# A change to a kernel

A Trainium2 kernel in raw Bass. Each change is traced through the code before it is run; then its result is given, and at the end why.

## The reference

~~~python
import numpy as np
import jax
import jax.numpy as jnp
def _softmax(x, axis=-1):
    return jax.nn.softmax(x, axis=axis)
def _gelu(x):
    return jax.nn.gelu(x, approximate=True)
def _silu(x):
    return jax.nn.silu(x)
def _sigmoid(x):
    return jax.nn.sigmoid(x)
def _layernorm(x, axis=-1, eps=1e-05):
    m = jnp.mean(x, axis=axis, keepdims=True)
    v = jnp.var(x, axis=axis, keepdims=True)
    return (x - m) / jnp.sqrt(v + eps)
def _scatter_add(tgt, idx, src, axis=0):
    return tgt.at[idx].add(src)
def _segment_sum(src, seg, n):
    return jax.ops.segment_sum(src, seg, n)
kernel_name = 'mk_cond_resid_d2_seqx_r4_352840'
def setup_inputs(seed: int=0):
    np.random.seed(seed)
    _w = jnp.asarray
    def _rec_inputs():
        import jax
        import jax.numpy as jnp
        _rk = jax.random.key(seed)
        x = 8.748e-05 + 1 * jax.random.normal(jax.random.fold_in(_rk, 1), (4, 512, 512), jnp.float32)
        _lenS = 512 - jax.random.randint(jax.random.fold_in(_rk, 7), (4,), 0, max(1, 512 // 4) + 1, jnp.int32)
        _lenS2 = 512 - jax.random.randint(jax.random.fold_in(_rk, 8), (4,), 0, max(1, 512 // 4) + 1, jnp.int32)
        fside_BxSx1_0 = -0.00499425 + 1.0058 * jax.random.normal(jax.random.fold_in(_rk, 11), (4, 512, 1), jnp.float32)
        cond_2048 = 0.00513981 + 1.0024 * jax.random.normal(jax.random.fold_in(_rk, 12), (4, 512), jnp.float32)
        return (x, fside_BxSx1_0, cond_2048)
    x, fside_BxSx1_0, cond_2048 = _rec_inputs()
    def _L0_cond_setup():
        import jax, jax.numpy as jnp
        import numpy as np
        G, N, K = (16, 512, 5120)
        key = jax.random.key(seed)
        k1, k2, k3 = jax.random.split(key, 3)
        return {'emb_s': jax.random.normal(k1, (G, N, 1), dtype=jnp.float32), 'emb_t': jax.random.normal(k2, (G, 1, N), dtype=jnp.float32), 'attention_weights': jax.random.normal(k3, (G, N, N), dtype=jnp.float32), 'k': K}
    _L0_cond_all = _L0_cond_setup()
    _L0_cond_in = {k: v for k, v in _L0_cond_all.items() if k in ()}
    del _L0_cond_all
    def _L1_cond_setup():
        import jax, jax.numpy as jnp
        import numpy as np
        DIM = 512
        H = 16
        DH = 128
        INNER = H * DH
        MLP = 4 * DIM
        B, T = (2, 512)
        EPS = 1e-06
        def _ln(x):
            mu = jnp.mean(x, axis=-1, keepdims=True)
            var = jnp.var(x, axis=-1, keepdims=True)
            return (x - mu) * jax.lax.rsqrt(var + EPS)
        key = jax.random.key(seed)
        ks = jax.random.split(key, 12)
        s = 0.02
        return {'x': jax.random.normal(ks[0], (B, T, DIM), jnp.float32), 'timestep_embed': jax.random.normal(ks[1], (B, DIM), jnp.float32), 'ada_w': jax.random.normal(ks[2], (DIM, 6 * DIM), jnp.float32) * s, 'ada_b': jnp.zeros((6 * DIM,), jnp.float32), 'qkv_w': jax.random.normal(ks[3], (DIM, 3 * INNER), jnp.float32) * s, 'qkv_b': jnp.zeros((3 * INNER,), jnp.float32), 'out_w': jax.random.normal(ks[4], (INNER, DIM), jnp.float32) * s, 'out_b': jnp.zeros((DIM,), jnp.float32), 'ffn_w1': jax.random.normal(ks[5], (DIM, MLP), jnp.float32) * s, 'ffn_b1': jnp.zeros((MLP,), jnp.float32), 'ffn_w2': jax.random.normal(ks[6], (MLP, DIM), jnp.float32) * s, 'ffn_b2': jnp.zeros((DIM,), jnp.float32)}
    _L1_cond_all = _L1_cond_setup()
    _L1_cond_in = {k: v for k, v in _L1_cond_all.items() if k in ('ada_w', 'ada_b', 'qkv_w', 'qkv_b', 'out_w', 'out_b', 'ffn_w1', 'ffn_b1', 'ffn_w2', 'ffn_b2')}
    del _L1_cond_all
    return {'x': x, 'fside_BxSx1_0': fside_BxSx1_0, 'cond_2048': cond_2048, 'L1_cond_ada_w': _L1_cond_in['ada_w'], 'L1_cond_ada_b': _L1_cond_in['ada_b'], 'L1_cond_qkv_w': _L1_cond_in['qkv_w'], 'L1_cond_qkv_b': _L1_cond_in['qkv_b'], 'L1_cond_out_w': _L1_cond_in['out_w'], 'L1_cond_out_b': _L1_cond_in['out_b'], 'L1_cond_ffn_w1': _L1_cond_in['ffn_w1'], 'L1_cond_ffn_b1': _L1_cond_in['ffn_b1'], 'L1_cond_ffn_w2': _L1_cond_in['ffn_w2'], 'L1_cond_ffn_b2': _L1_cond_in['ffn_b2']}
def reference(x, fside_BxSx1_0, cond_2048, L1_cond_ada_w, L1_cond_ada_b, L1_cond_qkv_w, L1_cond_qkv_b, L1_cond_out_w, L1_cond_out_b, L1_cond_ffn_w1, L1_cond_ffn_b1, L1_cond_ffn_w2, L1_cond_ffn_b2):
    import jax
    import jax.numpy as jnp
    def _L0_cond_ref(emb_s, emb_t, attention_weights, k):
        import jax, jax.numpy as jnp
        import numpy as np
        G, N, K = (16, 512, 5120)
        g, n = (emb_s.shape[0], emb_s.shape[1])
        adj = emb_s * emb_t
        att = jax.nn.softmax(attention_weights, axis=-1) * (1.0 / np.sqrt(n).astype(np.float32))
        adj = adj * att
        diag = jnp.arange(n)
        adj = adj.at[:, diag, diag].set(-jnp.inf)
        flat = adj.reshape(g, n * n)
        _, idx = jax.lax.top_k(flat, k)
        rows = jnp.arange(g)[:, None]
        out = jnp.zeros((g, n * n), dtype=adj.dtype).at[rows, idx].set(1.0)
        return out.reshape(g, n, n)
    def _L1_cond_ref(x, timestep_embed, ada_w, ada_b, qkv_w, qkv_b, out_w, out_b, ffn_w1, ffn_b1, ffn_w2, ffn_b2):
        import jax, jax.numpy as jnp
        import numpy as np
        DIM = 512
        H = 16
        DH = 128
        INNER = H * DH
        MLP = 4 * DIM
        B, T = (2, 512)
        EPS = 1e-06
        def _ln(x):
            mu = jnp.mean(x, axis=-1, keepdims=True)
            var = jnp.var(x, axis=-1, keepdims=True)
            return (x - mu) * jax.lax.rsqrt(var + EPS)
        Bc, Tc, D = x.shape
        ada = (timestep_embed @ ada_w + ada_b)[:, None, :]
        shift1, scale1, gate1, shift2, scale2, gate2 = jnp.split(ada, 6, axis=-1)
        x1 = _ln(x) * (1.0 + scale1) + shift1
        qkv = (x1 @ qkv_w + qkv_b).reshape(Bc, Tc, 3, H, DH)
        q, k, v = (qkv[:, :, 0], qkv[:, :, 1], qkv[:, :, 2])
        scale = DH ** (-0.5)
        attn = jnp.einsum('bthd,bshd->bhts', q, k) * scale
        attn = jax.nn.softmax(attn, axis=-1)
        attn_out = jnp.einsum('bhts,bshd->bthd', attn, v).reshape(Bc, Tc, INNER)
        attn_out = attn_out @ out_w + out_b
        x = x + gate1 * attn_out
        x2 = _ln(x) * (1.0 + scale2) + shift2
        h = jax.nn.gelu(x2 @ ffn_w1 + ffn_b1, approximate=False)
        x = x + gate2 * (h @ ffn_w2 + ffn_b2)
        return x
    x = x + _L0_cond_ref(fside_BxSx1_0, cond_2048[:, None, :], x, 5120)
    x = x + _L1_cond_ref(x, cond_2048, L1_cond_ada_w, L1_cond_ada_b, L1_cond_qkv_w, L1_cond_qkv_b, L1_cond_out_w, L1_cond_out_b, L1_cond_ffn_w1, L1_cond_ffn_b1, L1_cond_ffn_w2, L1_cond_ffn_b2)
    return x
_drawn_inputs = setup_inputs
def setup_inputs(seed=0):
    import zlib
    import numpy as np
    out = dict(_drawn_inputs(seed))
    spreads = {'L1_cond_ada_b': (0.0, 0.363),
     'L1_cond_qkv_b': (0.0, 0.385),
     'L1_cond_out_b': (0.0, 0.359),
     'L1_cond_ffn_b1': (0.0, 0.672),
     'L1_cond_ffn_b2': (0.0, 0.361)}
    factors = {}
    for name, (base, spread) in spreads.items():
        noise = np.random.default_rng([zlib.crc32(name.encode()), seed]).standard_normal(out[name].shape)
        drawn = base * np.exp(spread * noise) if base else spread * noise
        out[name] = jnp.asarray(drawn.astype(out[name].dtype))
    for name, factor in factors.items():
        out[name] = (out[name] * factor).astype(out[name].dtype)
    return out
~~~

## The kernel

This version passes the check below. Parts that the changes do not touch are left out, as marked.

~~~python
from contextlib import ExitStack
import numpy as np
import concourse.bass as bass
from concourse import mybir
F32 = mybir.dt.float32
F32R = mybir.dt.float32r
I32 = mybir.dt.int32
U16 = mybir.dt.uint16
BF16 = mybir.dt.bfloat16
F16 = mybir.dt.float16
ALU = mybir.AluOpType
ACT = mybir.ActivationFunctionType
AX = mybir.AxisListType
P = 128
B, T, D = 4, 512, 512
H, DH = 16, 128
F = 2048
KTOP = 5120
EPS = 1e-6
SCALE = DH ** -0.5
C = D // P
NT = T // P
KC = F // P
HALF = 1024
QUAD = 4
NHALF = 48
NQKV = 24
NUNIT = 12
STEPS = 32
# ... lines 30 to 35 stand in the diff
for _name, _n in (("bq", H), ("bk", H), ("bv", H), ("ob", C), ("b1", KC), ("b2", C),
                  ("ada_b", 6 * C), ("s", B * NT), ("cond", C * B)):
    COLS[_name] = (_at, _at + _n)
# ... lines 39 to 52 stand in the diff
    for q in range(QUAD):
        for j in range(2):
            place[v_half(q, j)] = (0, j)
    for h in range(H):
        place[qk_half(h)] = (1, h % 2)
    for n in range(NQKV, NHALF):
        place[n] = ((n - NQKV) // 2 % 2, n % 2)
# ... lines 60 to 62 left out
def qk_half(h):
    if h < 2:
        return 2 + h
    if h < 14:
        return 4 + 6 * ((h - 2) // 4) + 2 + (h - 2) % 4
    return 22 + h - 14
PLACE = places()
def block_kernel(nc, x, cond, weights, ada_w, cols, out):
    ctx = ExitStack()
    with ctx:
        here = [(nc.sbuf_base + 31) // 32 * 32]
        def at(name, shape, dt, offset):
            return nc.alloc_sbuf_tensor_at(name, shape, dt, offset=offset)
        def room(nbytes):
            offset = here[0]
            here[0] += (nbytes + 31) // 32 * 32
            assert here[0] <= nc.sbuf_usable_end, here[0]
            return offset
        def new(name, shape, dt):
            n = 4 if dt in (F32, F32R, I32) else 2
            for s in shape[1:]:
# ... lines 84 to 105 stand in the diff
        eqm = at("eqm", [P, NT * T], BF16, pt_at + NT * T * 4)
        gtm = at("gtm", [P, NT * T], BF16, pt_at + NT * T * 6)
        v_at = room(2 * 2 * NT * T * 4)
        v = at("v", [P, 2, 2, NT, QUAD * DH], F32R, v_at)
        yT = at("yT", [P, C, T], F32, v_at)
        z = at("z", [P, NT, D], F32, v_at + 8192)
# ... lines 112 to 117 stand in the diff
        halves = new("halves", [P, P], F16)
        before = new("before", [P, P], F16)
        ada = new("ada", [P, 6 * C, B], F32)
        ada1 = new("ada1", [P, 2 * C], F32)
        ada2 = new("ada2", [P, 4 * C], F32)
        scur = new("scur", [P, NT], F32)
        rowmax = new("rowmax", [P, NT], F32)
        nbias = new("nbias", [P, NT], F32)
        nxmax = new("nxmax", [P, NT], F32)
        rowsum = new("rowsum", [P, NT], F32)
        rinv = new("rinv", [P, NT], F32)
        stats = new("stats", [P, NT, 2, 6], F32)
        meanvar = new("meanvar", [P, NT, 2], F32)
        var = new("var", [P, NT], F32)
        std = new("std", [P, NT], F32)
        rstd = new("rstd", [P, NT], F32)
        newt = new("newt", [P, NT], F32)
        cand = new("cand", [P, 1], F32)
        ncand = new("ncand", [P, 1], F32)
        bit = new("bit", [P, 1], F32)
        nhbit = new("nhbit", [P, 1], F32)
        step_up = new("step_up", [P, 1], F32)
        found = new("found", [P, 1], F32)
        cnt_v = new("cnt_v", [P, 1], F16)
        cnt_s = new("cnt_s", [P, 1], F16)
        n_gt = new("n_gt", [P, 1], F16)
        n_eq = new("n_eq", [P, 1], F16)
        need = new("need", [P, 1], F32)
        rank0 = new("rank0", [P, 1], F32)
# ... lines 147 to 156 stand in the diff
        ada_done = sem("ada_done")
        q_done, k_done, v_done, pv_done = sem("q_done"), sem("k_done"), sem("v_done"), sem("pv_done")
        q_hi, k_hi, v_hi, o_hi = sem("q_hi"), sem("k_hi"), sem("v_hi"), sem("o_hi")
        q_lo, k_lo, v_lo, o_lo = sem("q_lo"), sem("k_lo"), sem("v_lo"), sem("o_lo")
        scores, nbias_ready, exp_done, prob_ready = (sem("scores"), sem("nbias_ready"),
                                                     sem("exp_done"), sem("prob_ready"))
        pt_done, pt_hi, pt_lo = sem("pt_done"), sem("pt_hi"), sem("pt_lo")
        y_done, y_gated, y_back = sem("y_done"), sem("y_gated"), sem("y_back")
        var_ready, std_ready, z_ready = sem("var_ready"), sem("std_ready"), sem("z_ready")
        zt_done, xt_hi, xt_lo = sem("zt_done"), sem("xt_hi"), sem("xt_lo")
        f_done, g_done, h_hi, h_lo = sem("f_done"), sem("g_done"), sem("h_hi"), sem("h_lo")
        y2_done, y2_gated, y2_back, out_ready = (sem("y2_done"), sem("y2_gated"), sem("y2_back"),
                                                 sem("out_ready"))
        xmax_ready, xexp_done, adj_ready, diag_done = (sem("xmax_ready"), sem("xexp_done"),
                                                       sem("adj_ready"), sem("diag_done"))
# ... lines 172 to 177 stand in the diff
        STORE_CREDIT = 16
        Y2_CREDIT = C
        block = ctx.enter_context(nc.Block())
        x_seq = x.rearrange("b (p i) d -> b p (i d)", p=P)
        out_seq = out.rearrange("b (p i) d -> b p (i d)", p=P)
        def seq(view, b):
            return view[b] if isinstance(b, int) else view[bass.ds(b, 1)].rearrange("a p n -> (a p) n")
        def wait_apart(eng, signal, value):
            eng.wait_ge(signal, value)
            eng.sem_inc(waits_met, 1)
        def w_wait(eng, b, n):
            eng.wait_ge(w_ready, b * NHALF + (n + 1 + W_CREDIT))
        @block.sync
        def _(sp):
            pairs = weights.rearrange("(m s) p n -> m s p n", s=2)
            def load_halves(b, lo, hi):
                with sp.Fori(lo // 2, hi // 2) as m:
                    for slot in range(2):
                        wait_apart(sp, w_ready, b * NHALF + m * 2 + (slot + W_CREDIT - 1))
# ... lines 197 to 205 stand in the diff
                    .then_inc(out_stored, 16)
            def sequence(b, first=False, last=False):
                load_halves(b, 0, 4)
                if not first:
                    store(b - 1)
                load_halves(b, 4, 8)
# ... lines 212 to 220 stand in the diff
            sequence(0, first=True)
            with sp.Fori(1, B - 1) as b:
# ... lines 223 to 225 left out
            sp.wait_ge(out_stored, 16 * B + STORE_CREDIT)
        @block.gpsimd
        def _(pool):
# ... lines 229 to 238 left out
            def clear_diagonal(t):
                wait_apart(pool, adj_ready, t + 1)
                nc.gpsimd.affine_select(out=adj[:, :, :], in_=adj[:, :, :], compare_op=ALU.not_equal,
                                        fill=minus_inf, base=0, pattern=[[-1, NT], [1, T]],
                                        channel_multiplier=-NT).then_inc(diag_done, 1)
            def split_lo(b, n):
                region, half = PLACE[n]
                span = slice(half * HALF, (half + 1) * HALF)
                pool.wait_ge(w_hi, b * NHALF + (n + 1))
                nc.gpsimd.tensor_tensor(w[:, region, 1, span], wraw[:, n % 2, :],
                                        w[:, region, 0, span].bitcast(F32), ALU.subtract)\
# ... lines 250 to 256 stand in the diff
            with pool.Fori(0, B - 1) as b:
                sequence(b)
            sequence(B - 1, last=True)
        @block.scalar
        def _(act_e):
# ... lines 262 to 279 stand in the diff
                                         bias=shift[:, c:c + 1], scale=scale1[:, c:c + 1]).then_inc(xt_hi, 1)
            def split_hi(b, n, freed, count):
                region, half = PLACE[n]
                act_e.wait_ge(freed, count)
                act_e.wait_ge(raw_in[n % 2], b * (16 * NHALF // 2) + 16 * (n // 2 + 1))
# ... lines 285 to 323 left out
            def head(b, h, last):
                for i in range(NT):
                    act_e.wait_ge(nbias_ready, b * (H * NT) + (h * NT + i + 1))
                    nc.scalar.activation(prob[:, i, :], bank[i][:, :], ACT.Exp, bias=nbias[:, i:i + 1],
                                         scale=SCALE, accum_out=rowsum[:, i:i + 1]).then_inc(exp_done, 1)
                if h + 1 < H:
                    qk_part(b, h + 1)
                if h + 2 < H:
                    split_qk(b, h + 2)
                elif h == 14:
                    split_unit(b, 1)
# ... lines 335 to 346 stand in the diff
                nc.scalar.activation(act[:, 0, h, :], bank[6][:, :], ACT.Identity, bias=col("bv", h))\
                    .then_inc(o_hi, 1)
            def sequence(b, last=False):
                split_qk(b, 0)
                split_qk(b, 1)
                for idx in range(QUAD):
                    v_part(b, idx)
                split_v(b, 1)
# ... lines 355 to 362 stand in the diff
                        topk_count(b + 1, step + 1)
                split_unit(b, 2)
                for u in range(1, 4):
# ... lines 366 to 372 stand in the diff
                    if f >= 4:
                        act_e.wait_ge(h_lo, b * KC + (f - 3))
                    nc.scalar.activation(tmp[:, f % 4, :], bank[4 + f % 4][:, :], ACT.Gelu,
                                         bias=col("b1", f)).then_inc(g_done, 1)
                    nc.scalar.activation(act[:, 0, f, :], bank[4 + f % 4][:, :], ACT.Gelu,
                                         bias=col("b1", f)).then_inc(h_hi, 1)
                    if f % 4 == 3:
                        split_unit(b, 4 + f // 4 + 2)
                for u in range(4):
                    for r in range(4):
# ... lines 383 to 398 stand in the diff
        @block.vector
        def _(dve):
            V = nc.vector
# ... lines 402 to 408 stand in the diff
                V.memset(bit[:, :], TOP_BIT)
                V.memset(nhbit[:, :], -TOP_BIT / 2)
                V.memset(ncand[:, :], 0.5 - TOP_BIT).then_inc(cand_ready, 1)
                dve.drain()
# ... lines 413 to 419 stand in the diff
            def topk_softmax(t):
                dve.wait_ge(xexp_done, t + 1)
                V.reciprocal(rinv[:, :], rowsum[:, :])
                dve.drain()
                for i in range(NT):
                    V.tensor_scalar(adj[:, i, :], adj[:, i, :], rinv[:, i:i + 1], float(np.float32(T ** -0.5)),
                                    ALU.mult, ALU.mult)
            def topk_adj(t):
                dve.drain()
                dve.wait_ge(tb_in, t * 16 + 16)
                for i in range(NT):
# ... lines 431 to 447 stand in the diff
                dve.drain()
                if step % LEVEL != LEVEL - 1:
# ... lines 450 to 456 stand in the diff
                if step < LEVEL:
                    V.tensor_scalar(low[:, :], keys16[:, :, 1], found[:, :], float(1 << 17),
                                    ALU.subtract, ALU.mult)
                    dve.drain()
                    V.tensor_tensor(low[:, :], low[:, :], keys16[:, :, 0], ALU.add)
                    dve.drain()
                    start_level(t, step + 1)
                else:
                    with nc.allow_low_precision(reason=EXACT):
                        V.tensor_scalar(eqm[:, :], low[:, :], found[:, :], None, op0=ALU.is_equal, op1=ALU.add,
                                        accum_out=n_eq[:, :])
                        V.tensor_scalar(gtm[:, :], low[:, :], found[:, :], None, op0=ALU.is_gt, op1=ALU.add,
# ... lines 469 to 476 stand in the diff
                V.scalar_tensor_tensor(eqm[:, :], rank, need[:, :], eqm[:, :], ALU.is_le, ALU.mult)
# ... lines 478 to 485 stand in the diff
                for i in range(NT):
                    V.bn_stats(stats[:, i, part, :], src[:, i, lo:hi])
            def normalise(k, src, parts):
                dve.drain()
                for i in range(NT):
                    V.bn_aggr(meanvar[:, i, :], stats[:, i, 0:parts, :].rearrange("p a s -> p (a s)"))
                dve.drain()
                V.tensor_scalar(var[:, :], meanvar[:, :, 1], EPS, None, ALU.add).then_inc(var_ready, 1)
                dve.wait_ge(std_ready, k + 1)
                V.reciprocal(rstd[:, :], std[:, :])
                dve.drain()
                V.tensor_tensor(newt[:, :], rstd[:, :], rstd[:, :], ALU.mult)
                dve.drain()
                V.tensor_tensor(newt[:, :], newt[:, :], var[:, :], ALU.mult)
                dve.drain()
                V.tensor_scalar(newt[:, :], newt[:, :], -0.5, 1.5, ALU.mult, ALU.add)
                dve.drain()
                V.tensor_tensor(rstd[:, :], rstd[:, :], newt[:, :], ALU.mult)
                dve.drain()
                for i in range(NT):
                    V.tensor_scalar(z[:, i, :], src[:, i, :], meanvar[:, i, 0:1], rstd[:, i:i + 1],
                                    ALU.subtract, ALU.mult).then_inc(z_ready, 1)
# ... lines 508 to 515 left out
            def v_part(b, idx):
                dve.wait_ge(v_hi, b * H + (idx + 1))
                bk = bank[4 + idx] if idx < 4 else bank[7]
                V.tensor_tensor(v[:, (idx // 4) % 2, 1, idx % 4, :], bk[:, :],
                                v[:, (idx // 4) % 2, 0, idx % 4, :].bitcast(F32), ALU.subtract).then_inc(v_lo, 1)
            def biased_lo(dst, src, bias, hi):
                return V.scalar_tensor_tensor(dst, src, bias, hi.bitcast(F32), ALU.add, ALU.subtract)
            def qk_part(b, h):
                dve.wait_ge(q_hi, b * H + (h + 1))
# ... lines 525 to 530 stand in the diff
                    if i < NT:
                        dve.wait_ge(scores, b * (H * NT) + (tile + i + 1))
                        V.reduce_max(rowmax[:, i:i + 1], bank[i][:, :], AX.X)
                    if i:
                        dve.wait_ge(exp_done, b * (H * NT) + (tile + i))
                        V.reciprocal(rinv[:, i - 1:i], rowsum[:, i - 1:i])
                    dve.drain()
                    if i < NT:
                        V.tensor_scalar(nbias[:, i:i + 1], rowmax[:, i:i + 1], -SCALE, None, ALU.mult)\
                            .then_inc(nbias_ready, 1)
                    if i:
                        V.tensor_scalar(prob[:, i - 1, :], prob[:, i - 1, :], rinv[:, i - 1:i], None, ALU.mult)\
# ... lines 543 to 562 stand in the diff
                                ALU.add, ALU.mult).then_inc(gated, 1)
# ... lines 564 to 567 left out
            def sequence(b, last=False):
                src = ada[:, 2 * C:6 * C, b] if isinstance(b, int) else \
                    ada[:, 2 * C:6 * C, bass.ds(b, 1)].rearrange("p c a -> p (c a)")
                V.tensor_copy(ada2[:, :], src)
                for idx in range(QUAD):
# ... lines 573 to 583 stand in the diff
                def attn_gate(u):
                    gate(y_done, y_gated, b, u, "ob", ada2[:, 0:C])
                def mlp_gate(u):
                    gate(y2_done, y2_gated, b, u, "b2", ada2[:, 3 * C:4 * C])
                def add_back(back, base, u):
                    dve.wait_ge(back, b * C + (u + 1))
                    part = slice(u * P, (u + 1) * P)
                    return V.tensor_tensor(x2[:, :, part], base[:, :, part],
                                           bank[u][:, :].rearrange("p (i j) -> p i j", i=NT), ALU.add)
                attn_gate(0)
                for u in range(1, 4):
                    for r in range(4):
                        step_at(("out", u, r))
                        if u > 1 and r == 0:
# ... lines 598 to 606 stand in the diff
                normalise(b * 2 + 1, x2, 2)
                modulate(b * 2 + 1, ada2[:, C:2 * C], ada2[:, 2 * C:3 * C])
# ... lines 609 to 616 left out
                for u in range(4):
                    for r in range(4):
# ... lines 619 to 633 stand in the diff
            def next_modulation(t):
                src = ada[:, 0:2 * C, t] if isinstance(t, int) else \
                    ada[:, 0:2 * C, bass.ds(t, 1)].rearrange("p c a -> p (c a)")
                V.tensor_copy(ada1[:, :], src)
            dve.wait_ge(small_in, 16)
# ... lines 639 to 646 stand in the diff
            ada_b = small[:, COLS["ada_b"][0]:COLS["ada_b"][1]]
            V.tensor_tensor(ada[:, :, :], bank[0][:, 0:6 * C * B].rearrange("p (m b) -> p m b", b=B),
                            ada_b.unsqueeze(2).to_broadcast([P, 6 * C, B]), ALU.add)
            dve.drain()
# ... lines 651 to 653 left out
            dve.drain()
# ... lines 655 to 664 left out
        def _(pe):
# ... lines 666 to 668 left out
                return pe.matmul(dst, w_lo_ap, x_hi_ap, start=False, stop=last)
# ... lines 670 to 682 stand in the diff
                for c in range(C):
                    for i in range(NT):
                        ins = pe.transpose(bank[c][:, i * P:(i + 1) * P], z[:, i, c * P:(c + 1) * P], ident[:, :])
                    ins.then_inc(zt_done, 1)
# ... lines 687 to 707 left out
            def qk_proj(b, h):
                w_wait(pe, b, qk_half(h))
                for which, bk, done in ((0, bank[4], q_done), (1, bank[5], k_done)):
                    if h == 0:
                        pe.wait_ge(v_lo, b * H + (which + 1))
                    for c in range(C):
                        part = slice((h % 2) * HALF + c * 2 * P + which * P, (h % 2) * HALF + c * 2 * P + which * P + P)
# ... lines 715 to 727 stand in the diff
                    wide(b, "out", 0, 0, 12, y_done)
                pe.wait_ge(prob_ready, b * (H * NT) + (h * NT + NT))
                for j in range(NT):
                    for i in range(NT):
# ... lines 732 to 737 stand in the diff
                q, m = h // QUAD, h % QUAD
                if m == 0:
                    pe.wait_ge(v_lo, b * H + 4 * (q + 1))
                pe.wait_ge(o_lo, b * H + (h + 1))
                for j in range(NT):
                    pe.wait_ge(pt_lo, b * (H * NT) + (h * NT + j + 1))
                    part = slice(m * P, (m + 1) * P)
                    ins = mm3(bank[6][:, :], v[:, q % 2, 0, j, part], v[:, q % 2, 1, j, part],
                              probT[:, 0, j, :], probT[:, 1, j, :], j == 0, j == NT - 1)
                ins.then_inc(pv_done, 1)
# ... lines 748 to 752 left out
            def wide(b, phase, u, lo, hi, done):
                unit = (0 if phase == "out" else 8) + u
                for kc in range(lo, hi):
# ... lines 756 to 766 left out
                    if kc == KC - 1:
                        ins.then_inc(done, 1)
            def between(b, place, last):
                if last:
                    return
                if place in SLOTS:
                    take_total(b + 1, SLOTS[place])
# ... lines 774 to 779 stand in the diff
                    unit = 4 + f // 4
                    part = slice(c * T + (f % 4) * P, c * T + (f % 4 + 1) * P)
                    return mm3(bank[4 + f % 4][:, :], w[:, unit % 2, 0, part], w[:, unit % 2, 1, part],
                               xT[:, 0, c, :], xT[:, 1, c, :], c == 0, c == C - 1)
                for c in range(C):
                    if c % 2 == 0:
                        w_wait(pe, b, NQKV + 8 + c // 2)
# ... lines 787 to 792 left out
                for f in range(4, KC):
                    if f % 4 == 0:
                        w_wait(pe, b, NQKV + 2 * (4 + f // 4) + 1)
# ... lines 796 to 798 left out
                    ins.then_inc(f_done, 1)
                    between(b, ("mlp_in", f // 4, f % 4), last)
            def sequence(b, last=False):
# ... lines 802 to 808 stand in the diff
                    for r in range(4):
# ... lines 810 to 816 left out
                mlp_in(b, last)
# ... lines 818 to 824 stand in the diff
                    pe.wait_ge(xt_lo, b * (2 * C) + 3 * C)
                transpose_back(b, 3, y2_gated, y2_back)
# ... lines 827 to 850 left out
    halves = np.empty((NHALF, P, HALF), qkv_w.dtype)
    for h in range(H):
        one = np.concatenate([q[:, :, h * DH:(h + 1) * DH], q[:, :, n + h * DH:n + (h + 1) * DH]], axis=2)
        halves[qk_half(h)] = pack(one)
    for g in range(H // QUAD):
        one = pack(q[:, :, 2 * n + g * QUAD * DH:2 * n + (g + 1) * QUAD * DH])
        halves[v_half(g, 0)], halves[v_half(g, 1)] = one[:, :HALF], one[:, HALF:]
# ... lines 858 to 888 left out
~~~

## The check

Each version is built for the chip and then run in the instruction-level simulator with its race detector on. The run must end, and the outputs must be finite and agree with the reference within bounds. A version can fail by a data race, a semaphore race, a deadlock, NaN or inf, wrong values, a read of memory that it has not written, or a refusal by the build. The simulator fills memory that was never written with NaN and refuses most reads of bytes that still belong to an earlier tile.

## Change 1, to the kernel above

~~~diff
--- before.py
+++ after.py
@@ -30,6 +30,8 @@
 LEVEL = 16
 NCOUNT = T * T // P // 2
 EXACT = "counts up to 2048 are exact in float16"
+FIRST_TOTAL = 5
+HEAD_STEPS = H - 1 - FIRST_TOTAL
 TOP_BIT = float(1 << (LEVEL - 1))
 COLS = {}
 _at = 0
@@ -39,14 +41,14 @@
     _at += _n
 NCOLS = _at
 def bisection_slots():
-    places = [("out", u, r) for u in range(1, 4) for r in range(4)][1:]
-    places += [("mlp_in", u, r) for u in range(4) for r in range(4)][3:]
+    places = [("out", u, r) for u in range(1, 4) for r in range(4)][1:-1]
+    places += [("mlp_in", u, r) for u in range(4) for r in range(4) if (u or r == 3) and (u == 0 or r)]
     places += [("mlp_out", u, r) for u in range(4) for r in range(4)]
-    del places[LEVEL]
-    return {place: step for step, place in enumerate(places[:STEPS])}
+    del places[LEVEL - HEAD_STEPS]
+    return {place: HEAD_STEPS + n for n, place in enumerate(places[:STEPS - HEAD_STEPS])}
 SLOTS = bisection_slots()
-RANK_SLOT = ("mlp_out", 2, 2)
-LN1_SLOT = ("mlp_out", 3, 3)
+RANK_SLOT = ("mlp_out", 1, 0)
+LN1_SLOT = ("mlp_out", 3, 1)
 ADA_STEP = 8
 def places():
     place = {}
@@ -84,22 +86,20 @@
                 n *= s
             return at(name, shape, dt, room(n))
         xm = new("xm", [P, NT, D], F32)
-        xn = new("xn", [P, NT, D], F32)
-        xt_at = room(2 * C * T * 4)
-        xT = at("xT", [P, 2, C, T], F32R, xt_at)
-        adj = at("adj", [P, NT, T], F32, xt_at)
-        adj_bits = adj[:, :, :].rearrange("p i d -> p (i d)").bitcast(I32)
-        flip = at("flip", [P, NT * T], I32, xt_at + NT * T * 4)
+        adj = new("adj", [P, NT, D], F32)
+        rank = adj[:, :, :].rearrange("p i d -> p (i d)")
+        keys = rank.bitcast(I32)
+        keys16 = rank.bitcast(U16).rearrange("p (n s) -> p n s", s=2)
+        xT = new("xT", [P, 2, C, T], F32R)
         wraw = new("wraw", [P, 2, HALF], F32)
         w = new("w", [P, 2, 2, 2 * HALF], F32R)
         qk = new("qk", [P, 2, 2, T], F32R)
         act_at = room(2 * KC * T * 4)
         act = at("act", [P, 2, KC, T], F32R, act_at)
         adaw = at("adaw", [P, C, 6 * D], F32, act_at)
-        prob = new("prob", [P, NT, T], F32)
-        rank = prob[:, :, :].rearrange("p i d -> p (i d)")
-        keys = rank.bitcast(I32)
-        keys16 = rank.bitcast(U16).rearrange("p (n s) -> p n s", s=2)
+        prob_at = room(NT * T * 4)
+        prob = at("prob", [P, NT, T], F32, prob_at)
+        xr = at("xr", [P, NT, D], F32, prob_at)
         pt_at = room(2 * NT * T * 4)
         probT = at("probT", [P, 2, NT, T], F32R, pt_at)
         low = at("low", [P, NT * T], F32, pt_at)
@@ -112,6 +112,9 @@
         x2 = at("x2", [P, NT, D], F32, v_at + 16384)
         tmp = at("tmp", [P, 4, T], F32, v_at + 24576)
         tb = new("tb", [P, T], F32)
+        flip = tb[:, :].bitcast(I32)
+        passed_v = tb[:, :].bitcast(BF16)
+        passed_s = new("passed_s", [P, NCOUNT], BF16)
         small = new("small", [P, NCOLS], F32)
         ident = new("ident", [P, P], F32)
         ones = new("ones", [P, P], F16)
@@ -147,10 +150,12 @@
         def col(name, i):
             return small[:, COLS[name][0] + i:COLS[name][0] + i + 1]
         bank = [ctx.enter_context(nc.psum_tensor(f"bank{i}", [P, 512], F32)) for i in range(8)]
-        total = bank[3]
+        def total(step):
+            return bank[7 if step < HEAD_STEPS else 3]
         def sem(name):
             return ctx.enter_context(nc.semaphore(name))
         small_in, ada_in, xn_in, tb_in = sem("small_in"), sem("ada_in"), sem("xn_in"), sem("tb_in")
+        xr_in = sem("xr_in")
         raw_in = [sem("raw_in0"), sem("raw_in1")]
         ident_zero, consts_ready = sem("ident_zero"), sem("consts_ready")
         w_hi, w_ready = sem("w_hi"), sem("w_ready")
@@ -172,6 +177,7 @@
         cand_ready, counted_v, counted_s, total_ready = (sem("cand_ready"), sem("counted_v"),
                                                          sem("counted_s"), sem("total_ready"))
         ties_counted, ranks_ready, xm_ready = sem("ties_counted"), sem("ranks_ready"), sem("xm_ready")
+        y2_added = sem("y2_added")
         out_stored = sem("out_stored")
         waits_met = sem("waits_met")
         W_CREDIT = 2
@@ -197,9 +203,11 @@
                         src = pairs[bass.ds(m, 1), slot].rearrange("a p n -> (a p) n")
                         sp.dma_start(wraw[:, slot, :], src).then_inc(raw_in[slot], 16)
             def load_x(b):
-                sp.dma_start(xn[:, :, :].rearrange("p i d -> p (i d)"), seq(x_seq, b)).then_inc(xn_in, 16)
+                sp.dma_start(rank, seq(x_seq, b)).then_inc(xn_in, 16)
                 row = cond[b:b + 1, :] if isinstance(b, int) else cond[bass.ds(b, 1), :]
                 sp.dma_start(tb[:, :], row.to_broadcast([P, T])).then_inc(tb_in, 16)
+            def load_x_again(b):
+                sp.dma_start(xr[:, :, :].rearrange("p i d -> p (i d)"), seq(x_seq, b)).then_inc(xr_in, 16)
             def store(b):
                 wait_apart(sp, out_ready, b + 1)
                 sp.dma_start(seq(out_seq, b), x2[:, :, :].rearrange("p i d -> p (i d)"))\
@@ -212,9 +220,14 @@
                 if not last:
                     wait_apart(sp, xm_ready, b + 1)
                     load_x(b + 1)
-                load_halves(b, 8, NHALF)
+                load_halves(b, 8, NQKV + 6)
+                if not last:
+                    wait_apart(sp, pt_done, b * (H * NT) + H * NT)
+                    load_x_again(b + 1)
+                load_halves(b, NQKV + 6, NHALF)
             sp.sem_inc(out_stored, STORE_CREDIT)
             load_x(0)
+            load_x_again(0)
             sp.dma_start(small[:, :], cols).then_inc(small_in, 16)
             for c in range(C):
                 sp.dma_start(adaw[:, c, :], ada_w[c * P:(c + 1) * P, :]).then_inc(ada_in, 16)
@@ -250,7 +263,7 @@
                     .then_inc(w_ready, 1)
             def sequence(b, last=False):
                 for n in range(NHALF):
-                    if n == NQKV + 4 and not last:
+                    if n == qk_half(5) and not last:
                         clear_diagonal(b + 1)
                     split_lo(b, n)
             clear_diagonal(0)
@@ -262,18 +275,19 @@
             def topk_exp(t):
                 act_e.wait_ge(xmax_ready, t + 1)
                 for i in range(NT):
-                    ins = nc.scalar.activation(adj[:, i, :], xn[:, i, :], ACT.Exp, bias=nxmax[:, i:i + 1],
+                    ins = nc.scalar.activation(adj[:, i, :], adj[:, i, :], ACT.Exp, bias=nxmax[:, i:i + 1],
                                                accum_out=rowsum[:, i:i + 1])
                 ins.then_inc(xexp_done, 1)
             def topk_count(t, step):
                 src = keys16[:, NCOUNT:, 1] if step < LEVEL else low[:, NCOUNT:]
                 act_e.wait_ge(cand_ready, t * STEPS + (step + 1))
                 with nc.allow_low_precision(reason=EXACT):
-                    nc.scalar.activation(gtm[:, 0:NCOUNT], src, ACT.Sign, bias=ncand[:, :],
+                    nc.scalar.activation(passed_s[:, :], src, ACT.Sign, bias=ncand[:, :],
                                          accum_out=cnt_s[:, :]).then_inc(counted_s, 1)
-            def ln(k, shift, scale1):
+            def ln_root(k):
                 act_e.wait_ge(var_ready, k + 1)
                 nc.scalar.activation(std[:, :], var[:, :], ACT.Sqrt).then_inc(std_ready, 1)
+            def ln_hi(k, shift, scale1):
                 for c in range(C):
                     act_e.wait_ge(zt_done, k * C + (c + 1))
                     nc.scalar.activation(xT[:, 0, c, :], bank[c][:, :], ACT.Identity,
@@ -335,12 +349,14 @@
                 for j in range(NT):
                     act_e.wait_ge(pt_done, b * (H * NT) + (h * NT + j + 1))
                     nc.scalar.copy(probT[:, 0, j, :], bank[j][:, :]).then_inc(pt_hi, 1)
-                if h == H - 2 and not last:
-                    topk_exp(b + 1)
                 if h + QUAD < H:
                     v_part(b, h + QUAD)
                     if h in (3, 7):
                         split_v(b, h // QUAD + 2)
+                if h == 1 and not last:
+                    topk_exp(b + 1)
+                if FIRST_TOTAL <= h + 1 < H and not last:
+                    topk_count(b + 1, h + 1 - FIRST_TOTAL)
                 if h == 13:
                     split_unit(b, 0)
                 act_e.wait_ge(pv_done, b * H + (h + 1))
@@ -355,8 +371,6 @@
                 qk_part(b, 0)
                 for h in range(H):
                     head(b, h, last)
-                if not last:
-                    topk_count(b + 1, 0)
                 def next_count(place):
                     step = SLOTS.get(place)
                     if not last and step is not None and step + 1 < STEPS:
@@ -366,7 +380,8 @@
                     for r in range(4):
                         next_count(("out", u, r))
                     split_unit(b, u + 2)
-                ln(b * 2 + 1, ada2[:, C:2 * C], ada2[:, 2 * C:3 * C])
+                ln_root(b * 2 + 1)
+                ln_hi(b * 2 + 1, ada2[:, C:2 * C], ada2[:, 2 * C:3 * C])
                 for f in range(KC):
                     next_count(("mlp_in", f // 4, f % 4))
                     act_e.wait_ge(f_done, b * KC + (f + 1))
@@ -383,16 +398,19 @@
                         next_count(("mlp_out", u, r))
                     if u < 2:
                         split_unit(b, 8 + u + 2)
+                        if u == 1 and not last:
+                            ln_root(b * 2 + 2)
                     elif u == 2 and not last:
                         split_v(b + 1, 0)
                 if not last:
-                    ln(b * 2 + 2, ada1[:, 0:C], ada1[:, C:2 * C])
+                    ln_hi(b * 2 + 2, ada1[:, 0:C], ada1[:, C:2 * C])
             act_e.wait_ge(small_in, 16)
             topk_exp(0)
             for step in range(STEPS):
                 topk_count(0, step)
             split_v(0, 0)
-            ln(0, ada1[:, 0:C], ada1[:, C:2 * C])
+            ln_root(0)
+            ln_hi(0, ada1[:, 0:C], ada1[:, C:2 * C])
             with act_e.Fori(0, B - 1) as b:
                 sequence(b)
             sequence(B - 1, last=True)
@@ -402,7 +420,7 @@
             def count(t, step):
                 src = keys16[:, :NCOUNT, 1] if step < LEVEL else low[:, :NCOUNT]
                 with nc.allow_low_precision(reason=EXACT):
-                    V.tensor_scalar(eqm[:, 0:NCOUNT], src, cand[:, :], None, op0=ALU.is_ge, op1=ALU.add,
+                    V.tensor_scalar(passed_v, src, cand[:, :], None, op0=ALU.is_ge, op1=ALU.add,
                                     accum_out=cnt_v[:, :]).then_inc(counted_v, 1)
             def start_level(t, step):
                 V.memset(cand[:, :], TOP_BIT)
@@ -413,7 +431,7 @@
                 count(t, step)
             def topk_rowmax(t):
                 dve.wait_ge(xn_in, t * 16 + 16)
-                V.tensor_reduce(nxmax[:, :], xn[:, :, :], AX.X, ALU.max, negate=True).then_inc(xmax_ready, 1)
+                V.tensor_reduce(nxmax[:, :], adj[:, :, :], AX.X, ALU.max, negate=True).then_inc(xmax_ready, 1)
                 src = small[:, COLS["s"][0]:COLS["s"][1]].rearrange("p (b i) -> p b i", b=B)
                 V.tensor_copy(scur[:, :], src[:, t, :] if isinstance(t, int) else
                               src[:, bass.ds(t, 1), :].rearrange("p a i -> p (a i)"))
@@ -431,17 +449,22 @@
                     ins = V.scalar_tensor_tensor(adj[:, i, :], tb[:, :], scur[:, i:i + 1], adj[:, i, :],
                                                  ALU.mult, ALU.mult)
                 ins.then_inc(adj_ready, 1)
-            def topk_flip(t):
-                dve.wait_ge(diag_done, t + 1)
-                V.tensor_scalar(flip[:, :], adj_bits, 31, -(1 << 31), ALU.arith_shift_right, ALU.bitwise_or)
-            def topk_keys(t):
-                dve.drain()
-                V.tensor_tensor(keys, adj_bits, flip[:, :], ALU.bitwise_xor)
-                dve.drain()
-                start_level(t, 0)
+            def topk_keys(t, lo, hi):
+                if lo == 0:
+                    dve.wait_ge(diag_done, t + 1)
+                for i in range(lo, hi):
+                    part = keys[:, i * T:(i + 1) * T]
+                    V.tensor_scalar(flip, part, 31, -(1 << 31), ALU.arith_shift_right, ALU.bitwise_or)
+                    dve.drain()
+                    V.tensor_tensor(part, part, flip, ALU.bitwise_xor)
+                    dve.drain()
             def topk_step(t, step):
+                topk_move(t, step)
+                if step % LEVEL != LEVEL - 1:
+                    count(t, step + 1)
+            def topk_move(t, step):
                 dve.wait_ge(total_ready, t * STEPS + (step + 1))
-                V.tensor_scalar(step_up[:, :], total[:, 0:1], float(KTOP - P * NCOUNT // 2) - 0.5, bit[:, :],
+                V.tensor_scalar(step_up[:, :], total(step)[:, 0:1], float(KTOP - P * NCOUNT // 2) - 0.5, bit[:, :],
                                 ALU.is_gt, ALU.mult)
                 dve.drain()
                 V.scalar_tensor_tensor(cand[:, :], step_up[:, :], nhbit[:, :], cand[:, :], ALU.add, ALU.add)
@@ -450,7 +473,6 @@
                     V.tensor_scalar(ncand[:, :], cand[:, :], -1.0, 0.5, ALU.mult, ALU.add).then_inc(cand_ready, 1)
                     V.tensor_scalar(bit[:, :], bit[:, :], 0.5, None, ALU.mult)
                     V.tensor_scalar(nhbit[:, :], nhbit[:, :], 0.5, None, ALU.mult)
-                    count(t, step + 1)
                     return
                 V.tensor_scalar(found[:, :], cand[:, :], -0.5, None, ALU.add)
                 dve.drain()
@@ -469,8 +491,8 @@
                                         accum_out=n_gt[:, :]).then_inc(ties_counted, 1)
             def topk_mask(t):
                 dve.wait_ge(ranks_ready, t + 1)
-                V.tensor_scalar(need[:, :], total[:, 0:1], -1.0, float(KTOP), ALU.mult, ALU.add)
-                V.tensor_copy(rank0[:, :], total[:, 1:2])
+                V.tensor_scalar(need[:, :], bank[3][:, 0:1], -1.0, float(KTOP), ALU.mult, ALU.add)
+                V.tensor_copy(rank0[:, :], bank[3][:, 1:2])
                 dve.drain()
                 V.tensor_tensor_scan(rank, eqm[:, :], eqm[:, :], rank0[:, :], ALU.add, ALU.max)
                 dve.drain()
@@ -478,8 +500,9 @@
                 dve.drain()
                 V.tensor_tensor(gtm[:, :], gtm[:, :], eqm[:, :], ALU.add)
                 dve.drain()
+                dve.wait_ge(xr_in, t * 16 + 16)
                 V.tensor_tensor(xm[:, :, :].rearrange("p i d -> p (i d)"),
-                                xn[:, :, :].rearrange("p i d -> p (i d)"), gtm[:, :], ALU.add)\
+                                xr[:, :, :].rearrange("p i d -> p (i d)"), gtm[:, :], ALU.add)\
                     .then_inc(xm_ready, 1)
                 dve.drain()
             def row_stats(src, part, lo, hi):
@@ -525,6 +548,19 @@
                 biased_lo(qk[:, 0, 1, :], bank[4][:, :], col("bq", h), qk[:, 0, 0, :]).then_inc(q_lo, 1)
                 dve.wait_ge(k_hi, b * H + (h + 1))
                 biased_lo(qk[:, 1, 1, :], bank[5][:, :], col("bk", h), qk[:, 1, 0, :]).then_inc(k_lo, 1)
+            def topk_under_head(t, h):
+                if h == 0:
+                    topk_rowmax(t)
+                elif h == 2:
+                    topk_softmax(t)
+                    topk_adj(t)
+                elif h == 3:
+                    topk_keys(t, 0, 2)
+                elif h == 4:
+                    topk_keys(t, 2, NT)
+                    start_level(t, 0)
+                elif h < H - 1 and h >= FIRST_TOTAL:
+                    count(t, h + 1 - FIRST_TOTAL)
             def head(b, h, last):
                 tile = h * NT
                 for i in range(NT + 1):
@@ -543,20 +579,18 @@
                             .then_inc(prob_ready, 1)
                 if h + 1 < H:
                     qk_part(b, h + 1)
-                elif not last:
-                    topk_flip(b + 1)
+                if FIRST_TOTAL <= h < H - 1 and not last:
+                    topk_move(b + 1, h - FIRST_TOTAL)
                 for j in range(NT):
                     dve.wait_ge(pt_hi, b * (H * NT) + (tile + j + 1))
                     V.tensor_tensor(probT[:, 1, j, :], bank[j][:, :], probT[:, 0, j, :].bitcast(F32),
                                     ALU.subtract).then_inc(pt_lo, 1)
                 if h + QUAD < H:
                     v_part(b, h + QUAD)
-                if h == H - 2 and not last:
-                    topk_softmax(b + 1)
+                if not last:
+                    topk_under_head(b + 1, h)
                 dve.wait_ge(o_hi, b * H + (h + 1))
                 biased_lo(act[:, 1, h, :], bank[6][:, :], col("bv", h), act[:, 0, h, :]).then_inc(o_lo, 1)
-                if h == H - 2 and not last:
-                    topk_adj(b + 1)
             def gate(done, gated, b, u, bias, gates):
                 dve.wait_ge(done, b * C + (u + 1 + (Y2_CREDIT if done is y2_done else 0)))
                 V.tensor_scalar(yT[:, u, :], bank[4 + u][:, :], col(bias, u), gates[:, u:u + 1],
@@ -573,11 +607,7 @@
                     v_part(b, idx)
                 qk_part(b, 0)
                 for h in range(H):
-                    if h == H - 2 and not last:
-                        topk_rowmax(b + 1)
                     head(b, h, last)
-                if not last:
-                    topk_keys(b + 1)
                 def step_at(place):
                     if not last and place in SLOTS:
                         topk_step(b + 1, SLOTS[place])
@@ -598,9 +628,9 @@
                             attn_gate(u - 1)
                         if r == 2:
                             add_back(y_back, xm, u - 1)
+                attn_gate(3)
                 dve.drain()
                 row_stats(x2, 0, 0, 3 * P)
-                attn_gate(3)
                 add_back(y_back, xm, 3)
                 dve.drain()
                 row_stats(x2, 1, 3 * P, D)
@@ -619,15 +649,16 @@
                         step_at(("mlp_out", u, r))
                         if u and r == 0:
                             mlp_gate(u - 1)
-                        if u and r == 2 and (last or u < 3):
+                        if (u, r) in ((1, 2), (2, 3)):
                             add_back(y2_back, x2, u - 1)
+                        if u == 3 and r == 0:
+                            add_back(y2_back, x2, 2).then_inc(y2_added, 1)
                         if not last and ("mlp_out", u, r) == RANK_SLOT:
                             topk_mask(b + 1)
+                            next_modulation(b + 1)
+                            row_stats(xm, 0, 0, D)
+                            normalise(b * 2 + 2, xm, 1)
                 if not last:
-                    next_modulation(b + 1)
-                    row_stats(xm, 0, 0, D)
-                    add_back(y2_back, x2, 2)
-                    normalise(b * 2 + 2, xm, 1)
                     modulate(b * 2 + 2, ada1[:, 0:C], ada1[:, C:2 * C])
                 mlp_gate(3)
                 add_back(y2_back, x2, 3).then_inc(out_ready, 1)
@@ -639,8 +670,8 @@
             topk_rowmax(0)
             topk_softmax(0)
             topk_adj(0)
-            topk_flip(0)
-            topk_keys(0)
+            topk_keys(0, 0, NT)
+            start_level(0, 0)
             for step in range(STEPS):
                 topk_step(0, step)
             dve.wait_ge(ada_done, 1)
@@ -670,13 +701,13 @@
             def take_total(t, step):
                 pe.wait_ge(counted_v, t * STEPS + (step + 1))
                 pe.wait_ge(counted_s, t * STEPS + (step + 1))
-                pe.matmul(total[:, 0:1], ones[:, :], cnt_v[:, :], start=True, stop=False)
-                pe.matmul(total[:, 0:1], halves[:, :], cnt_s[:, :], start=False, stop=True)\
+                pe.matmul(total(step)[:, 0:1], ones[:, :], cnt_v[:, :], start=True, stop=False)
+                pe.matmul(total(step)[:, 0:1], halves[:, :], cnt_s[:, :], start=False, stop=True)\
                     .then_inc(total_ready, 1)
             def take_ranks(t):
                 pe.wait_ge(ties_counted, t + 1)
-                pe.matmul(total[:, 0:1], ones[:, :], n_gt[:, :], start=True, stop=True)
-                pe.matmul(total[:, 1:2], before[:, :], n_eq[:, :], start=True, stop=True)\
+                pe.matmul(bank[3][:, 0:1], ones[:, :], n_gt[:, :], start=True, stop=True)
+                pe.matmul(bank[3][:, 1:2], before[:, :], n_eq[:, :], start=True, stop=True)\
                     .then_inc(ranks_ready, 1)
             def transpose_z(k):
                 pe.wait_ge(z_ready, k * NT + NT)
@@ -715,13 +746,17 @@
                         ins = mm3(bk[:, :], w[:, 1, 0, part], w[:, 1, 1, part], xT[:, 0, c, :], xT[:, 1, c, :],
                                   c == 0, c == C - 1)
                     ins.then_inc(done, 1)
-            def head(b, h):
+            def head(b, h, last):
                 pe.wait_ge(q_lo, b * H + (h + 1))
                 pe.wait_ge(k_lo, b * H + (h + 1))
                 for i in range(NT):
                     rows = slice(i * P, (i + 1) * P)
                     mm3(bank[i][:, :], qk[:, 0, 0, rows], qk[:, 0, 1, rows], qk[:, 1, 0, :], qk[:, 1, 1, :],
                         True, True).then_inc(scores, 1)
+                step = h - FIRST_TOTAL
+                if 0 <= step < HEAD_STEPS and not last:
+                    pe.wait_ge(v_lo, b * H + min(h + QUAD, H))
+                    take_total(b + 1, step)
                 if h + 1 < H:
                     qk_proj(b, h + 1)
                 if h == H - 1:
@@ -732,6 +767,8 @@
                         ins = pe.transpose(bank[j][:, i * P:(i + 1) * P], prob[:, i, j * P:(j + 1) * P], ident[:, :])
                     ins.then_inc(pt_done, 1)
                 if h + QUAD < H:
+                    if step >= 0 and not last:
+                        pe.wait_ge(cand_ready, (b + 1) * STEPS + (step + 2))
                     v_tile(b, h + QUAD)
                 if h == H - 1:
                     wide(b, "out", 0, 12, KC - 1, y_done)
@@ -774,6 +811,7 @@
                 if place == RANK_SLOT:
                     take_ranks(b + 1)
                 if place == LN1_SLOT:
+                    pe.wait_ge(y2_added, b + 1)
                     transpose_z(b * 2 + 2)
             def mlp_in(b, last):
                 def mm(f, c):
@@ -802,7 +840,7 @@
                 first_v_tiles(b)
                 qk_proj(b, 0)
                 for h in range(H):
-                    head(b, h)
+                    head(b, h, last)
                 wide(b, "out", 1, 0, 4, y_done)
                 wide(b, "out", 0, KC - 1, KC, y_done)
                 for u in range(1, 4):
@@ -818,7 +856,7 @@
                 for u in range(4):
                     for r in range(4):
                         wide(b, "mlp_out", u, 4 * r, 4 * r + 4, y2_done)
-                        if u and r == (2 if u == 3 else 1):
+                        if (u, r) in ((1, 1), (2, 3), (3, 0)):
                             transpose_back(b, u - 1, y2_gated, y2_back)
                         between(b, ("mlp_out", u, r), last)
                 if not last:
~~~

### Trace

1. Hunks in order.
- Constants: `FIRST_TOTAL = 5`, `HEAD_STEPS = 10`; new slot lists, `RANK_SLOT` and `LN1_SLOT` earlier.
- Buffers: `xn` goes; `adj`, `rank`, `keys`, `keys16` become one buffer; `xr` aliases `prob`; `flip` and `passed_v` alias `tb`; `passed_s` is new.
- `total(step)`: bank 7 for steps 0 to 9, bank 3 after. New semaphores `xr_in`, `y2_added`.
- SP: `load_x` targets `rank`; `load_x_again` waits `pt_done`.
- Pool: diagonal before half `qk_half(5)`.
- ACT: `topk_exp` moves from head 14 to head 1; counts in heads 4 to 14; `ln` is split in two.
- DVE: in-place keys; `topk_move` split out; `topk_under_head` at heads 0, 2, 3, 4 and 5 to 14; mask and normalise move to `("mlp_out", 1, 0)`.
- PE: totals in heads 5 to 14, a guard before `v_tile`, moved transposes.

2. Slots. The "out" list has 10 places, "mlp_in" 10, "mlp_out" 16. `del places[6]` drops `("out", 2, 3)`, and 22 are kept. Step 10 sits at `("out", 1, 1)`, 15 at `(2, 2)`, 16 at `(3, 0)`, 19 at `("mlp_in", 0, 3)`, 31 at `("mlp_out", 0, 2)`. The rank slot `(1, 0)` follows. Counts on ACT: `h + 1 - 5` for h = 4..14 gives steps 0..10. On DVE, `start_level` at h = 4 gives step 0 and h = 5..14 give 1..10. `topk_move` and `take_total` cover steps 0..9 in heads 5..14. The numbers agree.

3. Does bank 7 collide with the v tiles? At h = 5 `take_total` waits `v_lo >= b*16 + 9`, so tile 8 has been read by ACT and DVE. `v_tile(b, 9)` waits `cand_ready >= (b+1)*32 + 2`. That is signalled by the `ncand` write, two drains after `step_up` read bank 7. At h = 12..14 the bound is 16 and no v tile follows. The read at h = 14 precedes head 15's `prob_ready` on DVE, which PE awaits before "out" u = 3 uses bank 7. Closed.

4. Is there a wait cycle in head 5? PE needs `counted_v` and `counted_s` of step 0. DVE issues its count at the end of head 4, before waiting `o_hi`. ACT counts in head 4 after `cand_ready`, before `o_hi`. In head 5 `topk_move(0)` comes before DVE's `v_part(9)`, so the guard on `v_tile` can be met. No cycle.

5. SP: `load_halves(b, 8, 30)` needs `w_ready` through half 27, split in head 14. Then it awaits `pt_done` of head 15, which needs no half from 30 on. `xr` is thus written after the last transpose has read `prob`. The mask reads `xr` on DVE before head 0 of the next sequence raises `nbias_ready`, which gates the next `prob` write. `load_x` waits `xm_ready`, after the scan in `rank` and the last count in `tb`. Both are ordered.

6. `passed_v`: 1024 bf16 elements are 2048 bytes, the size of `tb`. `flip` is 512 int32, also 2048. `topk_adj` reads `tb` at head 2; `topk_keys` overwrites it only after `diag_done`, which follows `adj_ready`. Good.

7. Space grows by 2048. The big buffers are xm, adj, wraw, qk, prob 40960; xT, probT 32768; w, v 65536; act 65536; tb, passed_s 4096: together 208896. The small ones are 512 + 512 + 768 + 384 + 96 + 192 + 192 + 32 + 128 + 384 = 3200. The total is 212096, against the Trainium skill's SBUF figure of about 208 KiB, 212992. It fits unless `sbuf_base` leaves less than 212096 below `sbuf_usable_end`; its value is not printed.

8. The moved softmax. ACT at head 1 runs `topk_exp(b + 1)` with `accum_out=rowsum[:, i:i + 1]`. DVE runs `topk_softmax` under `elif h == 2`, where `V.reciprocal(rinv[:, :], rowsum[:, :])` reads those sums. Who else writes `rowsum`? ACT's `head` does: `activation(prob[:, i, :], bank[i], ACT.Exp, ..., accum_out=rowsum[:, i:i + 1])`, every head.

Run for b = 0. ACT head 1: attention exps, pt copies, `v_part`, then `topk_exp(1)` puts the sums of exp(x − max) in `rowsum[:, 0:4]`, then `o_hi`. ACT head 2: four attention exps overwrite `rowsum[:, 0]` to `[:, 3]`. DVE head 2: the loop waits `exp_done` up to `2*4 + 4`, so all four columns hold head 2's attention sums. Only after that, the `pt_lo` loop and `v_part(6)` does `topk_under_head(1, 2)` call `topk_softmax`. `xexp_done >= 2` has long been met, and the reciprocal takes attention sums.

Before the change both pieces sat in head 14. Head 15's exps had to wait for `nbias_ready`, which DVE raises only after `topk_softmax`, so the sums survived. Nothing restores that protection: one `rowsum` exists and nothing saves the sums at head 1.

9. Is it a race instead? Head 3's exps wait `nbias_ready`, raised after the reciprocal and its drain. Head 2's exps come before it through `exp_done`. ACT's two writes are on one FIFO queue, with DVE's wait on `o_hi` of head 1 between them. Every access is ordered; the data is simply another tensor's.

10. Effect. The divisor only cancels if it is constant over rows, since top-k is taken over the whole flattened matrix. The true sums vary with each row's maximum, and the attention sums vary otherwise. The selected 5120 positions of batches 1 to 3 therefore change in many rows. Each changed position moves `xm` by 1.0, roughly 2 in the output, and it also feeds the layernorm. All values stay finite.

11. Tail of the sequence. DVE normalises at `(1, 0)` and waits `std_ready`; ACT's `ln_root` follows `split_unit(b, 11)`, which needs PE through u = 1. PE's `transpose_back` at `(1, 1)` needs `mlp_gate(0)`, issued before the mask. The z transposes at `(3, 1)` wait `y2_added`, after banks 0 to 2 are read. No hang.

12. Weighing. The bank and slot moves hold. The `rowsum` overwrite is certain on every schedule for batches 1 to 3 and raises no error during the run. The tight space sum is only a possibility. The forecast is a run that ends with finite but wrong outputs.

Verdict before the run: it gives wrong values (chance of passing: 4 in 100).

### Result

The version gave wrong values.

~~~text
output 0 (4, 512, 512): relative error 7.293e-02 (under 2e-2 is asked for); farthest at (2, 272, 499): 1.5263268947601318 for 3.689718246459961
~~~

## Trying a fix

Step 8 found this fault; the miss of 2.163 at (2, 272, 499) is in batch 2, within step 10's forecast, and 7.293e-02 exceeds 2e-2. `topk_softmax` must read `rowsum` before head 2's exps; doing so in head 1 needs no second buffer.

~~~diff
--- before.py
+++ after.py
@@ -552,6 +552,7 @@
                 if h == 0:
                     topk_rowmax(t)
+                elif h == 1:
+                    topk_softmax(t)
                 elif h == 2:
-                    topk_softmax(t)
                     topk_adj(t)
                 elif h == 3:
~~~

In head 1 ACT's `topk_exp` follows `pt_done`, hence DVE's last read of that head's `rowsum`; head 2's exps wait for `nbias_ready`, which DVE raises after the moved reciprocal and its drain. The new wait on `xexp_done` follows DVE's `v_part(b, 5)` and precedes only its `o_hi` wait, so no cycle appears. Space and counts are unchanged. The remaining risk is a second value fault hidden by the wrong top-k choice. Chance of passing: 90 in 100.

The patched version passed the check.

The run confirms that dividing in head 1 cures the fault and raises no wait cycle; the patched version was not run on a chip. The absence of a cycle rested partly on ACT's left-out `v_part`. DVE now awaits `xexp_done` in the head that issues `topk_exp`, where change 1 awaited it one head later. A sum tile of its own for `topk_exp`, 32 more bytes in each partition, would let `topk_softmax` stay in head 2.

## Why change 1 failed

The rule comes from the code: `rowsum` has one set of four columns, and each `accum_out=rowsum[:, i:i + 1]` replaces one, so a sum has to be read before the next write to its column, which for `topk_exp`'s sums is the next head's exps. Before the change, `nbias_ready`, raised after the reciprocal, held head 15's exps back. The failing version's accesses to `rowsum` are all ordered by semaphores and queue order, so a chip would compute the same wrong divisor.

The trace in hindsight. The forecast was right. Step 8 decided it by asking who else writes `rowsum` between head 1 and the reciprocal in head 2; step 9 showed that the accesses are ordered, and step 10 gave an effect of the size reported.

Step 7 rested on an unprinted `sbuf_base`; the version built and ran, so space is settled, and the patched version adds no tile. Step 3 rested partly on ACT's `v_part` and step 11 on `split_unit`, whose bodies are left out. The run ended with values, so a hang is excluded.

To carry over. When a change moves a producer and its consumer apart, as into different iterations of a loop, list every other write to the scratch between them: here each head's `accum_out` rewrites `rowsum`, in perfect order.
